# A change to a kernel

A Trainium2 kernel in raw Bass for eight cores. Each change is traced through the code before it is run; then its result is given, and at the end why.

## The inputs

From the reference program:

~~~python
kernel_name = 'mk_seq_preln_d1_jaxref_2048_523892'
def setup_inputs(seed: int = 0):
    np.random.seed(seed)
    _w = jnp.asarray
    def _L0_attn_setup():
        import jax, jax.numpy as jnp
        import numpy as np
        DIM = 2048
        N_HEAD = 16
        HEAD_DIM = DIM // N_HEAD
        key = jax.random.key(seed)
        k1, k2, k3 = jax.random.split(key, 3)
        B, N = (8, 4096)
        x = jax.random.normal(k1, (B, N, DIM), dtype=jnp.float32)
        w_qkv = jax.random.normal(k2, (3 * DIM, DIM), dtype=jnp.float32) * DIM ** (-0.5)
        w_proj = jax.random.normal(k3, (DIM, DIM), dtype=jnp.float32) * DIM ** (-0.5)
        return {'x': x, 'w_qkv': w_qkv, 'w_proj': w_proj}
    _L0_attn_in = _L0_attn_setup()
    def _L0_ffn_setup():
        import jax, jax.numpy as jnp
        import numpy as np
        LHS_BITS = 8
        RHS_BITS = 8
        def fake_quant(x, bits, axes):
            qmax = 2.0 ** (bits - 1) - 1.0
            amax = jnp.max(jnp.abs(x), axis=axes, keepdims=True)
            scale = jnp.where(amax > 0, amax / qmax, jnp.ones_like(amax))
            q = jnp.clip(jnp.round(x / scale), -qmax, qmax) * scale
            return x + jax.lax.stop_gradient(q - x)
        key = jax.random.key(seed)
        k1, k2, k3 = jax.random.split(key, 3)
        B, S, D, F = (4, 2048, 2048, 2048)
        x = jax.random.normal(k1, (B, S, D), dtype=jnp.float32)
        kernel = jax.random.normal(k2, (D, F), dtype=jnp.float32) * (1.0 / np.sqrt(D))
        bias = jax.random.normal(k3, (F,), dtype=jnp.float32) * 0.02
        return {'x': x, 'kernel': kernel, 'bias': bias}
    _L0_ffn_in = _L0_ffn_setup()
    _d = {
        "L0_attn_x": _L0_attn_in["x"],
        "L0_attn_w_qkv": _L0_attn_in["w_qkv"],
        "L0_attn_w_proj": _L0_attn_in["w_proj"],
        "L0_ffn_kernel": _L0_ffn_in["kernel"],
        "L0_ffn_bias": _L0_ffn_in["bias"],
    }
    _x0 = _d["L0_attn_x"]
    _d["L0_attn_x"] = jax.random.normal(jax.random.fold_in(jax.random.key(seed), 1), (1, 8192, 2048), dtype=_x0.dtype)
    del _x0
    return _d
~~~

## The kernel

This version passes the check below. Parts that the changes do not touch are left out, as marked.

~~~python
import numpy as np
import ml_dtypes
import concourse.bass as bass
import concourse.mybir as mybir
from concourse.bass_utils import run_bass_kernel_spmd
BF = ml_dtypes.bfloat16
F32 = mybir.dt.float32
BF16 = mybir.dt.bfloat16
F16 = mybir.dt.float16
I16 = mybir.dt.int16
I8 = mybir.dt.int8
AF = mybir.ActivationFunctionType
# ... lines 13 to 15 left out
NT, NC, NE, NG = 8, 16, 48, 32
# ... lines 17 to 21 left out
NW, NX = 6, 4
HEADE, SE0, NP = 4, 6, 18
TAILE = NE - SE0 - 2 * NP
VT = 6
JOBS = ([(e, 0) for e in range(HEADE)] + [(e, 1) for e in range(HEADE)]
# ... lines 27 to 29 left out
NJ = len(JOBS)
JIDX = {jb: j for j, jb in enumerate(JOBS)}
NH = 2 * SE0
NQ = NJ - TAILE
# ... lines 34 to 36 left out
YORD = ([(k, u) for u in range(4) for k in range(2)]
        + [(k, u) for k in range(2, NT) for u in range(4)])
YIDX = {ku: y for y, ku in enumerate(YORD)}
L0, LP = P0 + 5, 6
# ... lines 41 to 43 left out
def _qbank(j):
    if j >= NQ:
        return SLOTB[(j - NQ) % 3]
# ... lines 47 to 49 left out
QBANK = [_qbank(j) for j in range(NJ)]
QPREV = [max([i for i in range(j) if QBANK[i] == QBANK[j]], default=None)
         for j in range(NJ)]
# ... lines 53 to 60 left out
def prod(p, m):
    if p == 0 and m in (2, 5):
        return 1 if m == 2 else 2
    if m in (2, 5):
        return 7 * p - 5 + (4 if m == 2 else 5)
    o = {1: 1, 4: 2, 3: 3, 7: 6, 6: 7}[m]
    if p == NP - 1 and m in (7, 6):
        o -= 2
    return 2 + 7 * p + o
def panel_steps(p):
    return (0, 1) if p < 2 else (1 + (p % 3 == 0) + (p % 6 == 1), 1)
def build_program():
    nc = bass.Bass("TRN2", target_bir_lowering=False,
                   dynamic_dma_scratch_size=8192)
    d_xatt = nc.dram_tensor("x_att", [NL, D], F32, kind="ExternalInput").ap()
    d_xres = nc.dram_tensor("x_res", [NL, D], F32, kind="ExternalInput").ap()
    d_wqkv = nc.dram_tensor("wqkv", [128 * NE, D], F32, kind="ExternalInput").ap()
    d_wp = nc.dram_tensor("wp", [512, 8192], F32, kind="ExternalInput").ap()
# ... lines 79 to 84 stand in the diff
    d_ks = nc.dram_tensor("ks_spill", [1, D], F32).ap()
    d_bq = nc.dram_tensor("bq_spill", [1, D], F32).ap()
    BASE = 8448
    def A(name, shape, dt, offset):
        return nc.alloc_sbuf_tensor_at(name, shape, dt, offset=BASE + offset)
    aT = A("aT", [128, 16384], F16, offset=0)
    qT = A("qT", [128, 16384], BF16, offset=32768)
    kT = A("kT", [128, 16384], BF16, offset=65536)
    vT = A("vT", [128, 16384], BF16, offset=98304)
    wpq = [A(f"wpq{u}", [128, 8192], BF16,
             offset=131072 + 16384 * u if u < 3 else 188416) for u in range(4)]
    wqb = [A(f"wqb{i}", [128, 2048], BF16,
             offset=180224 + 4096 * i if i < NW else 98304 + 4096 * (i - NW))
           for i in range(NW + NX)]
    sA = {m: A(f"sA{m}", [128, 4096], F16, offset=o)
          for m, o in ((1, 131072), (6, 139264), (7, 147456))}
    wS = {m: A(f"wS{m}", [128, 1024], BF16, offset=o)
          for m, o in ((2, 155648), (5, 157696), (6, 159744), (7, 161792),
                       (1, 208896))}
    part = [A(f"part{i}", [128, 512], F32, offset=216800 + 2048 * i)
            for i in range(2)]
    Ebuf = [A(f"Ebuf{i}", [128, 512], BF16, offset=204800 + 1024 * i)
            for i in range(2)]
# ... lines 108 to 113 stand in the diff
              offset=(131072 + 8192 * t) if t < 6 else (65536 + 8192 * (t - 6)))
            for t in range(NT)]
    abuf = [A(f"abuf{i}", [128, 2048], F16, offset=81920 + 4096 * i)
            for i in range(4)]
    wkf = [A(f"wkf{i}", [128, 2048], F32, offset=163840 + 8192 * i)
           for i in range(2)]
    kqr = [A(f"kqr{i}", [128, 2048], I8, offset=212704 + 2048 * i)
           for i in range(2)]
    bia = A("bia", [128, 2048], F32, offset=65536)
    kM = A("kM", [128, 128], F32, offset=204800)
    kMT = A("kMT", [128, 128], F32, offset=205312)
    kE = A("kE", [128, 256], F32, offset=205824)
    kRow = A("kRow", [128, 256], F32, offset=206848)
    kSm = A("kSm", [128, 32], F32, offset=207872)
    hst = A("hst", [128, 256], F32, offset=204800)
    sT = qT
    xqT = A("xqT", [128, 16384], BF16, offset=32768)
    yI = A("yI", [128, 16384], I16, offset=32768)
    xr = A("xr", [128, 16384], F32, offset=65536)
    kq = [A(f"kq{u}", [128, 8192], BF16,
            offset=16384 if u == 0 else 131072 + 16384 * (u - 1))
          for u in range(4)]
    V8 = [A(f"V8{i}", [128, 2048], BF16, offset=4096 * i) for i in range(2)]
    zb = A("zb", [128, 2048], F32, offset=8192)
    qx = A("qx", [128, 2048], BF16, offset=180224)
    bqb = A("bqb", [128, 2048], F32, offset=0)
    ksb = A("ksb", [128, 2048], F32, offset=212704)
    tt = [A(f"tt{i}", [128, 2048], F32, offset=184320 + 8192 * i)
# ... lines 142 to 153 left out
    C_MV2 = [196 + 2 * t for t in range(8)]
    C_NMU = [212 + t for t in range(8)]
    C_RS2 = [220 + t for t in range(8)]
    C_AM = [228 + t for t in range(8)]
    C_SC = [287 + t for t in range(8)]
    C_RR = [244 + t for t in range(8)]
    C_SX = [252 + t for t in range(8)]
    C_YM = [260, 262]
    C_SY = [268 + t for t in range(8)]
    C_RY = [276 + t for t in range(8)]
    C_EPS = 284
# ... lines 165 to 170 stand in the diff
            sems[name] = nc.semaphore(name).__enter__()
            cnt[name] = 0
        return sems[name]
    def inc(instr, name, k=1):
        h = S_(name)
        instr.then_inc(h, k)
        cnt[name] += k
        return (name, cnt[name])
    def wt(eng, handle):
        eng.wait_ge(S_(handle[0]), handle[1])
    def xr_half(b, h):
        c0 = 8192 * h + 1024 * b
        return xr[:, c0:c0 + 1024]
    def xr_quarter(b, u):
        c0 = 8192 * (u // 2) + 1024 * b + 512 * (u % 2)
# ... lines 186 to 195 left out
    def qkv_dst(e, h):
        T = (qT, kT, vT)[e // 16]
# ... lines 198 to 208 left out
    def piece_cols(t):
        c0 = 96 + 32 * (t - VT)
# ... lines 211 to 220 left out
    def w_half(p, i, h):
        return wqb[wslot(pair_cols(p)[i])][:, 1024 * h:1024 * (h + 1)]
# ... lines 223 to 225 left out
    def wait_job_evac(eng, j):
        if j % 2 == 0:
            eng.wait_ge(S_("qEvV"), j // 2 + 1)
        else:
            eng.wait_ge(S_("qEvS"), j // 2 + 1)
    with nc.Block() as blk:
        @blk.sync
        def _(sync):
            for t in range(NT):
                inc(sync.dma_start(xbuf[t][:, :],
                                   d_xatt[128 * t:128 * (t + 1), :]),
                    f"xL{t}", 16)
                if t == 0:
# ... lines 239 to 244 stand in the diff
                "bL", 16)
            for ft in range(NC):
                if ft == 1:
                    sync.wait_ge(S_("bQ"), 1)
                    inc(sync.dma_start(d_bq[:, :], bia[0:1, :]), "bSt", 16)
                sync.wait_ge(S_("kQ"), ft + 1)
                if ft + 2 < NC:
                    inc(sync.dma_start(
                        wkf[ft % 2][:, :],
                        d_wk[128 * (ft + 2):128 * (ft + 3), :]),
                        f"kL{ft % 2}", 16)
                u, f4 = ft // 4, ft % 4
                inc(sync.dma_start(
                    d_kq[128 * u:128 * (u + 1), 2048 * f4:2048 * (f4 + 1)],
# ... lines 259 to 285 stand in the diff
                    sync.wait_ge(S_("yRg"), 1)
# ... lines 287 to 300 stand in the diff
                "bqL", 16)
# ... lines 302 to 317 stand in the diff
                sync.wait_ge(S_("yRq"), i + 1)
                inc(sync.dma_start(
                    d_out[128 * k:128 * (k + 1), c0:c1],
                    xr_cols(k, c0, c1)), "oS", 16)
            sync.wait_ge(S_("oS"), 16 * (NT + 4))
        @blk.gpsimd
        def _(g):
            def wq_load(e):
                inc(g.dma_start(wqb[wslot(e)][:, :],
                                d_wqkv[128 * e:128 * (e + 1), :]),
                    f"wL{wslot(e)}", 16)
# ... lines 329 to 345 left out
                h = inc(g.tensor_tensor(rs, m2[:, :, 1],
                                        cc(C_NHALF).broadcast_to([128, 4]),
                                        ALU.pow), "aRs4")
                wt(g, h)
                inc(g.tensor_tensor(nb, m2[:, :, 0], rs, ALU.mult), "aRs4")
            def w_sums(p):
                wait_pair_loaded(g, p)
                if p >= 1:
                    g.wait_ge(S_("sMM"), prod(p - 1, 5))
                inc(g.tensor_tensor(wS[2][:, :], w_half(p, 1, 0), w_half(p, 1, 1),
# ... lines 356 to 361 stand in the diff
                    g.wait_ge(S_("kSp1"), 128)
                    g.wait_ge(S_("qMM"), NJ)
                else:
                    g.wait_ge(S_("pMM"), 28 + u)
                inc(g.dma_start(kq[u][:, :], d_kq[128 * u:128 * (u + 1), :],
                                max_dma_last_dim=2048), f"kqL{u}", 16)
            g.wait_ge(S_("vNh"), 1)
            rstd(0)
            for e in range(NW):
                if e < 5:
# ... lines 372 to 379 left out
                wq_load(e)
            for e in range(2):
                g.wait_ge(S_("qMM"), JIDX[(e, 1)] + 1)
                wq_load(e + NW + NX)
            w_sums(0)
            for e in range(2, NW):
                g.wait_ge(S_("qMM"), JIDX[(e, 1)] + 1)
                wq_load(e + NW + NX)
            for p in range(1, NP + 1):
                if p < NP:
# ... lines 390 to 397 stand in the diff
            g.wait_ge(S_("sMM"), prod(NP - 1, 1))
            wp_load(0, 0)
            wp_load(0, 1)
            g.wait_ge(S_("sMM"), prod(NP - 1, 6))
            wp_load(0, 2)
            wp_load(0, 3)
            for i in range(4):
                wp_load(1, i)
            g.wait_ge(S_("kQ"), NC - 1)
            wp_load(2, 0)
# ... lines 408 to 416 left out
            for n in range(NG):
# ... lines 418 to 426 left out
            for y in range(4 * (NT - 1)):
# ... lines 428 to 430 left out
                inc(g.tensor_tensor(tt[k % 3][:, cs], tt[k % 3][:, cs], bqb[:, cs],
                                    ALU.add), "yB")
            k = NT - 2
# ... lines 434 to 438 left out
            inc(g.tensor_tensor(h1, h1, tt[k % 3][:, 1024:2048], ALU.add), "yRg")
        @blk.scalar
        def _(s):
# ... lines 442 to 445 left out
            def norm4(t):
                s.wait_ge(S_("aRs4"), 2 * (t - VT) + 2)
# ... lines 448 to 453 left out
            def at_evac(t):
                s.wait_ge(S_("aT"), 2 * t + 2)
                src = pH[1][:, :].rearrange("p (c n) -> p c n", c=8)
                inc(s.copy(at_dst(t, 1), src), "aEvS")
            def q_evac(j):
                e, h = JOBS[j]
                s.wait_ge(S_("qMM"), j + 1)
                if e < 16:
                    inc(s.activation(qkv_dst(e, h), qkv_src(j), AF.Copy,
                                     scale=SCALE), "qEvS" if j % 2 else "qEvV")
                else:
                    inc(s.copy(qkv_dst(e, h), qkv_src(j)), "qEvS")
            def c_early(p):
# ... lines 467 to 470 left out
                s.wait_ge(S_("sMM"), prod(p, 4))
                inc(s.activation(qkv_dst(e2, 0), bank_src(st + 1), AF.Copy,
                                 scale=pair_scale(p)), "sC21")
                s.wait_ge(S_("sMM"), prod(p, 3))
                inc(s.activation(qkv_dst(e1, 1), bank_src(st + 2), AF.Copy,
                                 scale=pair_scale(p)), "sC12")
            def m2_copy(p):
                s.wait_ge(S_("sMM"), prod(p, 2))
                if p >= 2:
                    s.wait_ge(S_("sC22"), p - 1)
# ... lines 481 to 491 left out
                inc(i, "sEx")
            def mask(g):
                if g == 0:
                    s.wait_ge(S_("cN"), 16)
                    s.wait_ge(S_("sT"), NP)
                if g == 1:
                    s.wait_ge(S_("sC11"), NP)
                if g >= 2:
                    s.wait_ge(S_("sEx"), g - 1)
                inc(s.copy(pF[3 + g % 2].rearrange("p (j n) -> p j n", j=4),
# ... lines 502 to 514 stand in the diff
                    s.wait_ge(S_("lMu"), b + 1)
                    if b >= 1:
                        s.wait_ge(S_("lQ"), 2 * b)
                inc(s.activation(zb[:, cs], xr_half(b, h), AF.Identity,
                                 bias=cc(C_NMU[b])), "lC")
            def l_rstd(b):
                h = inc(s.activation(cc(C_RS2[b]), cc(C_MV2[b] + 1), AF.Ln,
                                     bias=cc(C_EPS)), "sS")
                wt(s, h)
                inc(s.activation(cc(C_RS2[b]), cc(C_RS2[b]), AF.Exp,
                                 scale=-0.5), "lRs")
# ... lines 526 to 554 left out
            for p in range(NP):
                c_early(p)
                if p + 1 < NP:
                    m2_copy(p + 1)
            for j in range(NH + 1, NQ, 2):
                q_evac(j)
                if j >= NQ - 3:
                    mask((j - NQ + 3) // 2)
            for sl in range(NS + 2):
                if 1 <= sl <= TAILE and (NQ + sl - 1) % 2 == 1:
                    q_evac(NQ + sl - 1)
                b, r = (sl - L0) // LP, (sl - L0) % LP
                if 0 <= b < NT:
                    if r < 2:
                        l_center(b, r)
                    if 3 <= r < 5:
# ... lines 571 to 576 stand in the diff
                    xres_load(sl // 4)
                if sl + 2 < NG:
                    mask(sl + 2)
                if 0 <= b < NT and r == 0:
                    l_rstd(b)
                r = sl - Y0 - 5
                if r in (3, 4):
                    y_round(r - 3)
                if r >= 8 and r % 4 == 0 and r // 4 < NT - 1:
                    y_round(r // 4)
            k = NT - 1
            s.wait_ge(S_("yS"), NT)
            for c0, c1 in LASTC[1:]:
                cs = slice(c0, c1)
                inc(s.activation(y_int(k)[:, cs], tt[k % 3][:, cs], AF.Relu,
                                 scale=cc(C_RY[k])), "yQ")
        @blk.vector
        def _(v):
            def stats(t):
# ... lines 596 to 604 left out
                inc(v.tensor_scalar(cc(C_MV[t] + 1), cc(C_MV[t] + 1), EPS, None,
                                    ALU.add), "aVar")
# ... lines 607 to 614 left out
            def stats4(t):
# ... lines 616 to 636 left out
                h1 = inc(v.tensor_scalar(m2[0:32, :, 1], m2[0:32, :, 1], EPS, None,
                                         ALU.add), "vS")
# ... lines 639 to 644 left out
            def x_transp(t):
                for i in range(4):
                    v.wait_ge(S_("aN4"), 4 * (t - VT) + i + 1)
                    inc(v.transpose(piece_dst(t, i),
                                    abuf[t % 4][:, 512 * i:512 * (i + 1)]), "aTd")
            def at_evac(t, both=False):
                v.wait_ge(S_("aT"), 2 * t + 1)
                src = pH[0][:, :].rearrange("p (c n) -> p c n", c=8)
                inc(v.tensor_copy(at_dst(t, 0), src), "aEvV")
                if both:
                    v.wait_ge(S_("aT"), 2 * t + 2)
                    src = pH[1][:, :].rearrange("p (c n) -> p c n", c=8)
                    inc(v.tensor_copy(at_dst(t, 1), src), "aEvS")
            def q_evac(j):
                e, h = JOBS[j]
                v.wait_ge(S_("qMM"), j + 1)
                if e < 16:
                    inc(v.tensor_scalar(qkv_dst(e, h), qkv_src(j), SCALE, None,
                                        ALU.mult), "qEvV")
                else:
                    inc(v.tensor_copy(qkv_dst(e, h), qkv_src(j)), "qEvV")
# ... lines 666 to 670 left out
            def bias_quant():
# ... lines 672 to 677 left out
                h = inc(v.tensor_scalar(bia[:, :], bia[:, :],
                                        cc(C_KR), MAGIC, ALU.mult, ALU.add),
# ... lines 680 to 737 left out
            def x_sum(m):
# ... lines 739 to 743 left out
                out, i0, i1, op = {
                    1: (sA[1][:, :], a11, a22, ALU.add),
                    6: (sA[6][:, :], a11, a12, ALU.add),
                    7: (sA[7][:, :], a21, a22, ALU.add),
                    4: (a21, a21, a11, ALU.subtract),
                    3: (a12, a12, a22, ALU.subtract)}[m]
                inc(v.tensor_tensor(out, i0, i1, op), "vSx")
            def x_back(h):
                a11, a21, a12, a22 = (aT[:, 4096 * i:4096 * (i + 1)]
                                      for i in range(4))
                v.wait_ge(S_("sMM"), prod(NP - 1, 3 if h else 4))
                if h:
                    inc(v.tensor_tensor(a12, a12, a22, ALU.add), "vXb")
                else:
                    inc(v.tensor_tensor(a21, a21, a11, ALU.add), "vXb")
            def w_diffs(p):
# ... lines 760 to 767 stand in the diff
                                    ALU.subtract), "wSd")
            def m5_add(p):
                v.wait_ge(S_("sMM"), prod(p, 5))
                v.wait_ge(S_("sE2"), p + 1)
                inc(v.scalar_tensor_tensor(
                    part[p % 2][:, :], pF[3 * (p % 2) + 2][:, :], pair_scale(p),
                    part[p % 2][:, :], ALU.mult, ALU.add), "sWp")
            def m1_sub(p):
                v.wait_ge(S_("sMM"), prod(p, 1))
                v.wait_ge(S_("sWp"), p + 1)
                inc(v.scalar_tensor_tensor(
                    part[p % 2][:, :], pF[3 * (p % 2)][:, :], pair_scale(p),
                    part[p % 2][:, :], ALU.mult, ALU.subtract), "sT")
            def c_late(p, i):
                e1, e2 = pair_cols(p)
                if i == 0:
                    if e1 == 16:
                        v.wait_ge(S_("bSt"), 16)
                    v.wait_ge(S_("sMM"), prod(p, 7))
                    v.wait_ge(S_("sT"), p + 1)
                    inc(v.scalar_tensor_tensor(
                        qkv_dst(e1, 0), bank_src(3 * (p % 2) + 1), pair_scale(p),
                        part_src(p), ALU.mult, ALU.add), "sC11")
                else:
                    v.wait_ge(S_("sMM"), prod(p, 6))
                    inc(v.scalar_tensor_tensor(
                        qkv_dst(e2, 1), bank_src(3 * (p % 2) + 2), pair_scale(p),
                        part_src(p), ALU.mult, ALU.add), "sC22")
# ... lines 796 to 800 left out
                    ALU.max, negate=True), "vMx")
            def a_recip(g):
                v.wait_ge(S_("sEx"), g + 1)
                if g >= 2:
                    v.wait_ge(S_("gNm"), g - 1)
                inc(v.reciprocal(cc(C_RD[g % 2], 4), cc(C_DEN[g % 2], 4)),
                    "vRc")
            def a_transp(g):
                v.wait_ge(S_("gNm"), g + 1)
                if g == 0:
                    v.wait_ge(S_("kRs"), 16 * NC)
# ... lines 812 to 817 stand in the diff
                    v.wait_ge(S_(f"xrL{b}"), 16)
                xq4 = xr_quarter(b, u)
                h = inc(v.tensor_tensor(xq4, pF[SLOTB[(P0 + 4 * b + u) % 3]][:, :], xq4,
                                        ALU.add), "pEv")
                wt(v, h)
                return inc(v.bn_stats(cc(C_BN2[b % 2] + 6 * u, 6), xq4), "vS")
            def l_mean(b, h):
                wt(v, h)
                h = inc(v.bn_aggr(cc(C_MV2[b], 2), cc(C_BN2[b % 2], 24)), "vS")
                wt(v, h)
                inc(v.tensor_scalar(cc(C_NMU[b]), cc(C_MV2[b]), -1.0, None,
# ... lines 829 to 834 left out
            def l_scale(b, h0, h1):
                wt(v, h0)
                wt(v, h1)
                h = inc(v.tensor_tensor(cc(C_AM[b]), cc(C_AM[b]),
                                        cc(C_AM[b] + 8), ALU.max), "vS")
                wt(v, h)
                scale_of(cc(C_AM[b]), cc(C_SC[b]), cc(C_RR[b]), "lR")
                v.wait_ge(S_("lRs"), b + 1)
                inc(v.tensor_tensor(cc(C_SX[b]), cc(C_SC[b]), cc(C_RS2[b]),
                                    ALU.mult), "lSx")
# ... lines 845 to 852 stand in the diff
                y = YIDX[(k, u)]
                v.wait_ge(S_("yMM"), y + 1)
                if u == 0:
                    v.wait_ge(S_("lSx"), k + 1)
                if k == 0 and u == 0:
                    v.wait_ge(S_("ksL"), 16)
                cs = slice(512 * u, 512 * (u + 1))
                return inc(v.scalar_tensor_tensor(
                    tt[k % 3][:, cs], pF[y % 4][:, :], cc(C_SX[k]),
                    ksb[:, cs], ALU.mult, ALU.mult), "yEv")
            def y_bias(h, cs):
                wt(v, h)
                t7 = tt[(NT - 1) % 3][:, cs]
                return inc(v.tensor_tensor(t7, t7, bqb[:, cs], ALU.add), "vS")
# ... lines 867 to 872 left out
            def y_add_half(k):
                v.wait_ge(S_("yZ"), k + 1)
                h0 = xr_half(k, 0)
                inc(v.scalar_tensor_tensor(h0, y_int(k)[:, 0:1024], cc(C_SY[k]), h0,
                                           ALU.mult, ALU.add), "yR")
            def y_add(k):
                v.wait_ge(S_("yZ"), k + 1)
                inc(v.scalar_tensor_tensor(xr_tile(k), halves(y_int(k)),
                                           cc(C_SY[k]), xr_tile(k), ALU.mult,
                                           ALU.add), "yR")
# ... lines 883 to 904 left out
            v.wait_ge(S_("qEvV"), 2)
# ... lines 906 to 914 left out
            for p in range(NP):
# ... lines 916 to 921 left out
                if p + 1 < NP:
# ... lines 923 to 933 left out
            for j in range(NH, NQ):
# ... lines 935 to 939 left out
            for sl in range(NS + 1):
                if sl < NG:
                    row_max(sl)
                if 1 <= sl <= NG:
                    a_transp(sl - 1)
                f = sl - 1
                if 0 <= f < TAILE and (NQ + f) % 2 == 0:
                    q_evac(NQ + f)
                if P0 <= f < Y0:
                    b, u = (f - P0) // 4, (f - P0) % 4
# ... lines 950 to 955 stand in the diff
                    if f > Y0 and YORD[f - Y0 - 1][1] == 3:
                        y_scale(YORD[f - Y0 - 1][0])
                    if k == NT - 1:
                        h_ev = y_bias(h_ev, slice(512 * u, 512 * (u + 1)))
                    if k == NT - 1 and u >= 1:
                        if u == 1:
                            wt(v, h_ev)
                            h_y0 = inc(v.reduce_max(
                                cc(C_YM[k % 2] + 1), tt[k % 3][:, 0:1024], AX.X),
                                "vS")
# ... lines 966 to 970 left out
                if sl < NG:
                    a_recip(sl)
                b, r = (sl - L0) // LP, (sl - L0) % LP
                if 0 <= b < NT:
                    if r == 1:
                        h_l0 = l_max(b, 0)
                    elif r == 2:
                        l_scale(b, h_l0, l_max(b, 1))
                    elif r >= 4:
                        l_quant(b, r - 4)
                r = sl - Y0 - 7
                if r in (3, 4):
                    y_add(r - 3)
                if r >= 8 and r % 4 == 0 and r // 4 < NT - 2:
                    y_add(r // 4)
                if sl == NS - 2:
                    y_add_half(NT - 2)
            k = NT - 1
            for h2, (f0, f1) in enumerate(LASTF):
# ... lines 990 to 996 left out
                v.wait_ge(S_("yMM"), 4 * NT + h2)
# ... lines 998 to 1011 left out
            for i, (c0, c1) in enumerate(LASTC):
# ... lines 1013 to 1020 left out
                inc(v.scalar_tensor_tensor(xp, y_int(k)[:, c0:c1], cc(C_SY[k]), xp,
                                           ALU.mult, ALU.add), "yRq")
        @blk.tensor
        def _(tn):
            def a_transpose(t):
                tn.wait_ge(S_("aN"), t + 1)
                for hb in range(2):
                    if t >= 1:
                        tn.wait_ge(S_("aEvV" if hb == 0 else "aEvS"), t)
                    for j in range(8):
                        c = 8 * hb + j
                        tr = tn.transpose(pH[hb][:, 128 * j:128 * (j + 1)],
                                          abuf[t % 4][:, 128 * c:128 * (c + 1)],
                                          ident[:, :])
                    inc(tr, "aT")
            def q_part(j, c0, c1):
                e, h = JOBS[j]
                if c0 == 0:
# ... lines 1039 to 1042 left out
                    if j == NH:
                        tn.wait_ge(S_("sT"), NP - 1)
                    elif j == NH + 1:
                        tn.wait_ge(S_("sC11"), NP - 1)
                    elif j == NH + 2:
                        tn.wait_ge(S_("sC22"), NP - 1)
                    elif j == NQ + 2:
                        tn.wait_ge(S_("sC22"), NP)
                for c in range(c0, c1):
                    if c == NC // 2 and j in (NH, NQ):
# ... lines 1053 to 1060 left out
            def q_tiles(j, t0, t1, a=0, b=NC):
# ... lines 1062 to 1065 left out
                if 4 * h + t1 <= VT:
                    tn.wait_ge(S_("aEvV"), 4 * h + t1)
                    tn.wait_ge(S_("aEvS"), 4 * h + t1)
                else:
                    tn.wait_ge(S_("aTd"), 4 * (4 * h + t1 - VT))
# ... lines 1071 to 1076 left out
                if t1 == 4 and b == NC:
                    inc(mm, "qMM")
            def product(p, m):
                st = 3 * (p % 2)
                a11, x4, x3, a22 = (aT[:, 4096 * i:4096 * (i + 1)]
                                    for i in range(4))
                w, x, bank = {
                    2: (wS[2][:, :], a11, st + 1), 5: (wS[5][:, :], a22, st + 2),
                    1: (wS[1][:, :], sA[1][:, :], st),
                    4: (w_half(p, 1, 1), x4, st + 1),
                    3: (w_half(p, 0, 0), x3, st + 2),
# ... lines 1088 to 1106 stand in the diff
                        wait_job_evac(tn, (5, 11)[p])
                        tn.wait_ge(S_("vSx"), 1)
                elif m == 4:
                    wait_pair_loaded(tn, p)
                    tn.wait_ge(S_("sE2"), p + 1)
                    if p == 0:
                        tn.wait_ge(S_("vSx"), 4)
                elif m == 3:
                    tn.wait_ge(S_("sWp"), p + 1)
# ... lines 1116 to 1122 stand in the diff
                first = m in (2, 5, 1)
                for c in range(NC // 2):
                    mm = tn.matmul(pF[bank][:, :], w[:, 128 * c:128 * (c + 1)],
                                   x[:, 512 * c:512 * (c + 1)],
                                   start=first and c == 0, stop=c == NC // 2 - 1,
                                   skip_group_check=not first)
                inc(mm, "sMM")
            def scores(g):
                if g == 0:
                    tn.wait_ge(S_("qEvV"), NQ // 2)
                    tn.wait_ge(S_("qEvS"), NQ // 2)
                    tn.wait_ge(S_("sC11"), NP)
                    tn.wait_ge(S_("sC21"), NP)
                if g == 16:
                    tn.wait_ge(S_("qEvV"), NJ // 2)
                    tn.wait_ge(S_("qEvS"), NJ // 2)
                    tn.wait_ge(S_("sC12"), NP)
                    tn.wait_ge(S_("sC22"), NP)
                tn.wait_ge(S_("sMk"), g + 1)
                for j in range(4):
                    out = pF[3 + g % 2][:, 128 * j:128 * (j + 1)]
                    c0 = 512 * g + 128 * j
# ... lines 1145 to 1154 stand in the diff
                    cs = slice(128 * j, 128 * (j + 1))
                    c0 = 512 * (g % 4) + 128 * j
                    mm = tn.matmul(pF[2][:, cs],
                                   V8[(g // 4) % 2][:, c0:c0 + 128],
                                   aTT[g % 2][:, cs], start=True, stop=True)
                inc(mm, "tO")
            def p_part(b, u, c0, c1):
                f = P0 + 4 * b + u
                if c0 == 0:
                    if u == 0:
                        tn.wait_ge(S_("sSt"), 4 * b + 3)
                    if b == 0:
                        tn.wait_ge(S_(f"wpL{u}"), 64)
                    if f - 3 < P0:
                        wait_job_evac(tn, NQ + f - 3)
                    else:
                        tn.wait_ge(S_("pEv"), f - 3 - P0 + 1)
                for m in range(c0, c1):
                    if u == 0 and m == 12:
                        tn.wait_ge(S_("sSt"), 4 * b + 4)
                    mm = tn.matmul(pF[SLOTB[f % 3]][:, :],
                                   sT[:, 2048 * b + 128 * m:
                                      2048 * b + 128 * (m + 1)],
                                   wpq[u][:, 512 * m:512 * (m + 1)],
                                   start=(m == 0), stop=(m == NC - 1))
                if c1 == NC:
                    inc(mm, "pMM")
            def y_part(k, u, c0, c1):
# ... lines 1183 to 1189 stand in the diff
                        tn.wait_ge(S_("pEv"), 32)
                    if y == 0:
                        tn.wait_ge(S_("pEv"), 31)
                        tn.wait_ge(S_("sSt"), NG)
                        tn.wait_ge(S_("sEx"), NG)
                    if y >= 4:
                        tn.wait_ge(S_("yEv"), y - 3)
                w = kq[u].rearrange("p (f c n) -> p c f n", f=4, c=NC, n=128)
                for c in range(c0, c1):
                    mm = tn.matmul(pF[y % 4][:, :],
                                   xqT[:, 2048 * k + 128 * c:
# ... lines 1201 to 1205 left out
            def y_last():
                k, u = NT - 1, 3
                w = kq[u].rearrange("p (f c n) -> p c f n", f=4, c=NC, n=128)
                for h, (f0, f1) in enumerate(LASTF):
                    if h == 0:
                        tn.wait_ge(S_("yEv"), 4 * NT - 4)
                    elif h == 1:
                        tn.wait_ge(S_("sEx"), NG)
                    else:
                        tn.wait_ge(S_("pEv"), 32)
                    for c in range(NC):
                        mm = tn.matmul(pF[3 + h][:, 0:128 * (f1 - f0)],
                                       xqT[:, 2048 * k + 128 * c:
# ... lines 1219 to 1261 left out
            for p in range(NP):
# ... lines 1263 to 1265 left out
                if p + 1 < NP:
                    product(p + 1, 2)
                    product(p + 1, 5)
                product(p, 7)
                product(p, 6)
            for j in range(NH, NQ):
                q_part(j, 0, NC)
            for sl in range(NS):
                if 1 <= sl < NG:
                    scores(sl)
                for half in range(2):
# ... lines 1277 to 1282 stand in the diff
                        p_part((sl - P0) // 4, (sl - P0) % 4, c0, c1)
                    elif sl < NS - 1:
                        y_part(*YORD[sl - Y0], c0, c1)
                    elif half == 0:
                        y_last()
                    if half == 1 and 2 <= sl <= NG + 1:
                        av(sl - 2)
    return nc
_CACHE = {}
def _host_inputs(L0_attn_x, L0_attn_w_qkv, L0_attn_w_proj, L0_ffn_kernel,
                 L0_ffn_bias):
    x = np.ascontiguousarray(np.asarray(L0_attn_x, dtype=np.float32)[0])
    Wqkv = np.asarray(L0_attn_w_qkv, dtype=np.float32)
    Wqkv = np.ascontiguousarray(
        Wqkv.reshape(NE, 128, 4, NC, 32).transpose(0, 2, 4, 3, 1)).reshape(128 * NE, D)
    Wp = np.asarray(L0_attn_w_proj, dtype=np.float32).reshape(4, 512, NC, 128)
    Wp = np.ascontiguousarray(Wp.transpose(0, 3, 2, 1)).reshape(512, 8192)
    Wk = np.asarray(L0_ffn_kernel, dtype=np.float32).reshape(NC, 128, NC, 128)
    Wk = np.ascontiguousarray(Wk.transpose(2, 1, 3, 0)).reshape(D, D)
# ... lines 1302 to 1307 stand in the diff
    neg = m.astype(BF)
    a2 = np.arange(2)
    a4 = np.arange(4)
    a8 = np.arange(8)
    a16 = np.arange(16)
    toks = (128 * a8[:, None, None] + a16[None, :, None]
            + 16 * a8[None, None, :]).reshape(-1)
    in_maps, rows_all = [], []
    for k in range(8):
        rows = (a16[None, None, :, None] * 512 + 64 * k
                + 8 * a8[:, None, None, None] + 2 * a4[None, :, None, None]
                + a2[None, None, None, :]).reshape(-1)
        rows_all.append(rows)
        xa = x[1024 * k + toks]
        xa = np.concatenate([
            xa[:128 * VT].reshape(128 * VT, 4, NC, 32).transpose(0, 2, 1, 3).reshape(
                128 * VT, D),
            xa[128 * VT:].reshape(NT - VT, 4, 32, 4, 512).transpose(
                0, 3, 2, 1, 4).reshape(128 * (NT - VT), D)])
        in_maps.append({
# ... lines 1328 to 1334 stand in the diff
    in_maps, rows_all = _host_inputs(L0_attn_x, L0_attn_w_qkv, L0_attn_w_proj,
                                     L0_ffn_kernel, L0_ffn_bias)
    if "p" not in _CACHE:
        _CACHE["p"] = build_program()
    res = run_bass_kernel_spmd(_CACHE["p"], in_maps, core_ids=list(range(8)))
    out = np.empty((1, 8192, 2048), dtype=np.float32)
    for k in range(8):
        out[0, rows_all[k]] = res.results[k]["out"]
    return out
~~~

## The check

Each version is built for the chip and then run in the instruction-level simulator with its race detector on. The run must end, and the outputs must be finite and agree with the reference within bounds. A version can fail by a data race, a semaphore race, a deadlock, NaN or inf, wrong values, a read of memory that it has not written, or a refusal by the build. The simulator fills memory that was never written with NaN and refuses most reads of bytes that still belong to an earlier tile.

## Change 1, to the kernel above

~~~diff
--- before.py
+++ after.py
@@ -79,6 +79,7 @@
     d_wk = nc.dram_tensor("wk", [D, D], F32, kind="ExternalInput").ap()
     d_bias = nc.dram_tensor("bias", [1, D], F32, kind="ExternalInput").ap()
     d_ident = nc.dram_tensor("ident", [128, 128], F16, kind="ExternalInput").ap()
+    d_idb = nc.dram_tensor("idb", [128, 128], BF16, kind="ExternalInput").ap()
     d_neg = nc.dram_tensor("neg", [128, 128], BF16, kind="ExternalInput").ap()
     d_out = nc.dram_tensor("out", [NL, D], F32, kind="ExternalOutput").ap()
     d_kq = nc.dram_tensor("kq_spill", [512, 8192], I8).ap()
@@ -108,6 +109,7 @@
     aTT = [A(f"aTT{i}", [128, 512], BF16, offset=206848 + 1024 * i)
            for i in range(2)]
     ident = A("ident", [128, 128], F16, offset=210944)
+    idb = A("idb", [128, 128], BF16, offset=210944)
     neg = A("neg", [128, 128], BF16, offset=211200)
     cols = A("cols", [128, 312], F32, offset=211456)
     xbuf = [A(f"xbuf{t}", [128, 2048], F32,
@@ -165,6 +167,8 @@
     C_NHALF = 285
     pF = [nc.alloc_psum_tensor(f"pF{i}", [128, 512], F32) for i in range(6)]
     pH = [nc.alloc_psum_tensor(f"pH{i}", [128, 1024], F16) for i in range(2)]
+    pV = pH[0][:, :].bitcast(BF16)
+    pL = pH[1][:, :].bitcast(BF16)
     sems, cnt = {}, {}
     def S_(name):
         if name not in sems:
@@ -239,6 +243,7 @@
                     inc(sync.dma_start(ident[:, :], d_ident[:, :]), "cL", 16)
             inc(sync.dma_start(neg[:, :], d_neg[:, :]), "cN", 16)
             sync.wait_ge(S_("qMM"), 8)
+            inc(sync.dma_start(idb[:, :], d_idb[:, :]), "cI", 16)
             inc(sync.dma_start(wkf[0][:, :], d_wk[0:128, :]), "kL0", 16)
             inc(sync.dma_start(wkf[1][:, :], d_wk[128:256, :]), "kL1", 16)
             inc(sync.dma_start(bia[:, :], d_bias.partition_broadcast(128)),
@@ -259,27 +264,6 @@
                     kqr[ft % 2][:, :]), f"kSp{ft % 2}", 16)
                 inc(sync.dma_start(d_ks[:, 128 * ft:128 * (ft + 1)],
                                    kRow[0:1, 0:128]), "kRs", 16)
-            def v_transpose(b):
-                if b == 0:
-                    sync.wait_ge(S_("qEvV"), NQ // 2)
-                    sync.wait_ge(S_("qEvS"), NQ // 2)
-                    sync.wait_ge(S_("sC11"), NP)
-                    sync.wait_ge(S_("sC21"), NP)
-                elif b == 4:
-                    sync.wait_ge(S_("qEvV"), NJ // 2)
-                    sync.wait_ge(S_("qEvS"), NJ // 2)
-                    sync.wait_ge(S_("sC12"), NP)
-                    sync.wait_ge(S_("sC22"), NP)
-                if b >= 2:
-                    sync.wait_ge(S_("tO"), 4 * b - 4)
-                inc(sync.dma_start_transpose(
-                    V8[b % 2].rearrange("p (c n) -> p c n", c=NC),
-                    vT[:, 2048 * b:2048 * (b + 1)]), f"vT{b}", 16)
-            def l_transpose(b):
-                sync.wait_ge(S_("lQ"), 2 * b + 2)
-                inc(sync.dma_start_transpose(
-                    xqT[:, 2048 * b:2048 * (b + 1)].rearrange(
-                        "p (c n) -> p c n", c=NC), qx[:, :]), f"lT{b}", 16)
             def out_store(k):
                 sync.wait_ge(S_("yR"), k + 1)
                 if k == NT - 2:
@@ -287,14 +271,6 @@
                 inc(sync.dma_start(
                     d_out[128 * k:128 * (k + 1), :].rearrange(
                         "p (h c) -> p h c", h=2), xr_tile(k)), "oS", 16)
-            for b in range(5):
-                v_transpose(b)
-            l_transpose(0)
-            v_transpose(5)
-            v_transpose(6)
-            l_transpose(1)
-            v_transpose(7)
-            l_transpose(2)
             sync.wait_ge(S_("tO"), NG)
             sync.wait_ge(S_("bSt"), 16)
             inc(sync.dma_start(bqb[:, :], d_bq.partition_broadcast(128)),
@@ -302,16 +278,7 @@
             sync.wait_ge(S_("kRs"), 16 * NC)
             inc(sync.dma_start(ksb[:, :], d_ks.partition_broadcast(128)),
                 "ksL", 16)
-            l_transpose(3)
-            l_transpose(4)
-            out_store(0)
-            l_transpose(5)
-            out_store(1)
-            l_transpose(6)
-            out_store(2)
-            out_store(3)
-            l_transpose(7)
-            for k in range(4, NT - 1):
+            for k in range(NT - 1):
                 out_store(k)
             k = NT - 1
             for i, (c0, c1) in enumerate(LASTC):
@@ -356,6 +323,10 @@
                                     ALU.add), "wSg")
                 inc(g.tensor_tensor(wS[5][:, :], w_half(p, 0, 0), w_half(p, 0, 1),
                                     ALU.add), "wSg")
+                if p >= 1:
+                    g.wait_ge(S_("sMM"), prod(p - 1, 1))
+                inc(g.tensor_tensor(wS[1][:, :], w_half(p, 0, 0), w_half(p, 1, 1),
+                                    ALU.add), "wSg")
             def kq_load(u):
                 if u == 0:
                     g.wait_ge(S_("kSp0"), 128)
@@ -390,8 +361,8 @@
                     w_sums(p)
                 e = NW + NX + NW + 2 * (p - 3)
                 if p >= 3 and e < NE:
-                    g.wait_ge(S_("wSg"), 2 * p)
-                    g.wait_ge(S_("wSd"), 3 * p)
+                    g.wait_ge(S_("wSg"), 3 * p)
+                    g.wait_ge(S_("wSd"), 2 * p)
                     g.wait_ge(S_("sMM"), prod(p - 1, 3))
                     wq_load(e)
                     wq_load(e + 1)
@@ -502,13 +473,16 @@
                            neg[:, :].unsqueeze(1).broadcast_to([128, 4, 128])), "sMk")
             def xres_load(b):
                 s.wait_ge(S_("tS"), 4 * b + 4)
-                s.wait_ge(S_(f"vT{b}"), 16)
+                s.wait_ge(S_("vP"), 2 * b + 2)
                 inc(s.dma_start(
                     xr_tile(b), d_xres[128 * b:128 * (b + 1), :].rearrange(
                         "p (h c) -> p h c", h=2)), f"xrL{b}", 16)
             def st_evac(g):
                 s.wait_ge(S_("tO"), g + 1)
                 inc(s.copy(sT[:, 512 * g:512 * (g + 1)], pF[2][:, :]), "sSt")
+            def lt_evac(n):
+                s.wait_ge(S_("lT"), n + 1)
+                inc(s.copy(xqT[:, 1024 * n:1024 * (n + 1)], pL), "lE")
             def l_center(b, h):
                 cs = slice(1024 * h, 1024 * (h + 1))
                 if h == 0:
@@ -571,6 +545,9 @@
                         l_round(b, r - 3)
                 if sl < NG:
                     exps(sl)
+                b2, r2 = (sl - L0 - 6) // LP, (sl - L0 - 6) % LP
+                if 0 <= b2 < NT and r2 < 2:
+                    lt_evac(2 * b2 + r2)
                 if 2 <= sl < NG + 2:
                     st_evac(sl - 2)
                 if sl < NG and sl % 4 == 3:
@@ -760,8 +737,6 @@
                 wait_pair_loaded(v, p)
                 if p >= 1:
                     v.wait_ge(S_("sMM"), prod(p - 1, 6))
-                inc(v.tensor_tensor(wS[1][:, :], w_half(p, 0, 0), w_half(p, 1, 1),
-                                    ALU.add), "wSd")
                 inc(v.tensor_tensor(wS[6][:, :], w_half(p, 1, 0), w_half(p, 0, 0),
                                     ALU.subtract), "wSd")
                 inc(v.tensor_tensor(wS[7][:, :], w_half(p, 0, 1), w_half(p, 1, 1),
@@ -812,6 +787,13 @@
                 if g >= 2:
                     v.wait_ge(S_("tO"), g - 1)
                 inc(v.transpose(aTT[g % 2][:, :], Ebuf[g % 2][:, :]), "vTr")
+            def v8_evac(m):
+                v.wait_ge(S_("vP"), m + 1)
+                if m >= 4:
+                    v.wait_ge(S_("tO"), 2 * m - 6)
+                inc(v.tensor_copy(
+                    V8[(m // 2) % 2][:, 1024 * (m % 2):1024 * (m % 2) + 1024],
+                    pV), "vE")
             def p_evac(b, u):
                 v.wait_ge(S_("pMM"), 4 * b + u + 1)
                 if u == 0:
@@ -845,8 +827,8 @@
             def l_quant(b, h):
                 cs = slice(1024 * h, 1024 * (h + 1))
                 v.wait_ge(S_("lZ"), 2 * b + h + 1)
-                if b >= 1 and h == 0:
-                    v.wait_ge(S_(f"lT{b - 1}"), 16)
+                if b >= 1:
+                    v.wait_ge(S_("lT"), 2 * b - 1 + h)
                 inc(v.tensor_scalar(qx[:, cs], zb[:, cs], MAGIC, None,
                                     ALU.subtract), "lQ")
             def y_evac(k, u):
@@ -950,6 +932,8 @@
                     h_bn = p_evac(b, u)
                     if u == 3:
                         l_mean(b, h_bn)
+                if sl < NG and sl % 2 == 1:
+                    v8_evac(sl // 2)
                 if Y0 <= f < NS - 1:
                     k, u = YORD[f - Y0]
                     h_ev = y_evac(k, u)
@@ -1088,19 +1072,19 @@
                     7: (wS[7][:, :], sA[7][:, :], st + 1),
                     6: (wS[6][:, :], sA[6][:, :], st + 2)}[m]
                 if m == 2:
-                    tn.wait_ge(S_("wSg"), 2 * p + 1)
+                    tn.wait_ge(S_("wSg"), 3 * p + 1)
                     if p >= 2:
                         tn.wait_ge(S_("sC11"), p - 1)
                     else:
                         wait_job_evac(tn, (6, 9)[p])
                 elif m == 5:
-                    tn.wait_ge(S_("wSg"), 2 * p + 2)
+                    tn.wait_ge(S_("wSg"), 3 * p + 2)
                     if p >= 2:
                         tn.wait_ge(S_("sC22"), p - 1)
                     else:
                         wait_job_evac(tn, (7, 10)[p])
                 elif m == 1:
-                    tn.wait_ge(S_("wSd"), 3 * p + 1)
+                    tn.wait_ge(S_("wSg"), 3 * p + 3)
                     if p >= 2:
                         tn.wait_ge(S_("sT"), p - 1)
                     else:
@@ -1116,7 +1100,7 @@
                     if p == 0:
                         tn.wait_ge(S_("vSx"), 5)
                 elif m == 7:
-                    tn.wait_ge(S_("wSd"), 3 * p + 3)
+                    tn.wait_ge(S_("wSd"), 2 * p + 2)
                     tn.wait_ge(S_("sC21"), p + 1)
                 else:
                     tn.wait_ge(S_("sC12"), p + 1)
@@ -1145,10 +1129,30 @@
                     mm = tn.matmul(out, qT[:, c0:c0 + 128], kT[:, c0:c0 + 128],
                                    start=False, stop=True, skip_group_check=True)
                 inc(mm, "tS")
+            def v_transpose(m):
+                if m == 0:
+                    tn.wait_ge(S_("cI"), 16)
+                    tn.wait_ge(S_("aEvV"), VT)
+                else:
+                    tn.wait_ge(S_("vE"), m)
+                for j in range(8):
+                    c0 = 1024 * m + 128 * j
+                    tr = tn.transpose(pV[:, 128 * j:128 * (j + 1)],
+                                      vT[:, c0:c0 + 128], idb[:, :])
+                inc(tr, "vP")
+            def l_transpose(n):
+                tn.wait_ge(S_("lQ"), n + 1)
+                if n >= 1:
+                    tn.wait_ge(S_("lE"), n)
+                for j in range(8):
+                    c0 = 1024 * (n % 2) + 128 * j
+                    tr = tn.transpose(pL[:, 128 * j:128 * (j + 1)],
+                                      qx[:, c0:c0 + 128], idb[:, :])
+                inc(tr, "lT")
             def av(g):
                 tn.wait_ge(S_("vTr"), g + 1)
-                if g % 4 == 0:
-                    tn.wait_ge(S_(f"vT{g // 4}"), 16)
+                if g % 2 == 0:
+                    tn.wait_ge(S_("vE"), g // 2 + 1)
                 if g >= 1:
                     tn.wait_ge(S_("sSt"), g)
                 for j in range(4):
@@ -1183,7 +1187,7 @@
                 y = YIDX[(k, u)]
                 if c0 == 0:
                     if u == 0:
-                        tn.wait_ge(S_(f"lT{k}"), 16)
+                        tn.wait_ge(S_("lE"), 2 * k + 2)
                     if k == 0:
                         tn.wait_ge(S_(f"kqL{u}"), 16)
                     if y == 1:
@@ -1277,6 +1281,11 @@
                     c0, c1 = 8 * half, 8 * half + 8
                     if sl == 0 and half == 1:
                         scores(0)
+                    if half == 1 and sl < NG and sl % 2 == 1:
+                        v_transpose(sl // 2)
+                    b2, r2 = (sl - L0 - 5) // LP, (sl - L0 - 5) % LP
+                    if half == 1 and 0 <= b2 < NT and r2 < 2:
+                        l_transpose(2 * b2 + r2)
                     if sl < P0:
                         q_part(NQ + sl, c0, c1)
                     elif sl < Y0:
@@ -1302,6 +1311,7 @@
     biasr = np.ascontiguousarray(
         np.asarray(L0_ffn_bias, dtype=np.float32).reshape(1, D))
     ident = np.eye(128, dtype=np.float16)
+    idb = np.eye(128).astype(BF)
     m = np.full((128, 128), -1e30, dtype=np.float32)
     tok = 2 * (np.arange(128) // 32) + np.arange(128) % 2
     m[tok[:, None] == tok[None, :]] = 0.0
@@ -1328,7 +1338,7 @@
             "x_att": np.ascontiguousarray(xa),
             "x_res": np.ascontiguousarray(x[rows]),
             "wqkv": Wqkv, "wp": Wp, "wk": Wk, "bias": biasr,
-            "ident": ident, "neg": neg,
+            "ident": ident, "idb": idb, "neg": neg,
         })
     return in_maps, rows_all
 def kernel(L0_attn_x, L0_attn_w_qkv, L0_attn_w_proj, L0_ffn_kernel, L0_ffn_bias):
~~~

### Trace

1. Hunks in order.
- New DRAM input `idb` (bf16 identity); SBUF `idb` at offset 210944, the same bytes as `ident`.
- `pV`, `pL`: bf16 bitcasts of `pH[0]`, `pH[1]`.
- Sync: `idb` load on `cI`; all DMA transposes removed, with their waits; `out_store` runs for 0..6 in one loop.
- GpSimd: `w_sums` now also writes `wS[1]`; `wSg` becomes 3 per panel, `wSd` 2.
- Scalar: `xres_load` waits `vP`; new `lt_evac` writes `xqT` from `pL`, inc `lE`.
- Vector: `w_diffs` loses `wS[1]`; new `v8_evac` (`vE`); `l_quant` waits `lT` per half.
- Tensor: new wait counts in `product`; new `v_transpose` (`vP`) and `l_transpose` (`lT`); `av` waits `vE`; `y_part` waits `lE`.
- Host: `idb` built and passed.

2. `idb` over `ident`. Does a late `ident` read meet the load? The load follows `sync.wait_ge(S_("qMM"), 8)`. The first eight jobs are e=0..3 with h=0 and h=1. A job with h=1 goes through `4 * h + t1 <= VT`, so it needs `aEvV` and `aEvS` up to 6, meaning all six `a_transpose` calls have finished. The Trainium skill (TensorE) has matmuls start and complete in program order, so `qMM`≥8 covers every printed reader of `ident`. The size is 128×2 = 256 bytes, ending at 211200 where `neg` starts. First use is behind `tn.wait_ge(S_("cI"), 16)`. Closed.

3. Legality of the transposes. Inputs `vT` and `qx` are bf16, `idb` is bf16 and the outputs are bf16 views. Each output is 128 adjacent columns starting at 128j, an even run on a 4-byte boundary. The Trainium skill (PSUM) says a 2-byte transpose then puts each element at its own address. Eight blocks fill 1024×2 = 2048 bytes, exactly one bank. Evacuation is by VectorE and ScalarE reads of PSUM, allowed at any dtype, into SBUF. Legal.

4. Are the banks free? `pH` is read by `at_evac`. `v_transpose(0)` waits `aEvV`≥VT. `l_transpose(0)` has no such wait for `pH[1]`; however the tensor queue already waited `aEvS`≥6 in `q_tiles`. In the slot loop, scores use `pF[3 + g % 2]`, `av` uses `pF[2]`, and p and y parts use `pF`. The bank map is partly left out, but `pF` has six banks and the printed users in that phase stay inside it. Closed as far as printed.

5. V contents. The block transpose gives out[q, 128j+i] = vT[i, c0+q], the same arrangement as `"p (c n) -> p c n"`, with m covering half of one b. Who has written `vT` before m=0? The removed waits were `qEvV`, `qEvS` ≥NQ//2, `sC11`, `sC21`. They also stand in `scores(0)`, issued at sl=0; `v_transpose(0)` is at sl=1. For b=4 (m=8, sl=17) the other four stand in `scores(16)` at sl=16. Both come earlier in the same queue. Closed.

6. V8 slots. `v8_evac(m)` writes half m%2 of `V8[(m//2)%2]`. The old tenant is m−4, read by `av(2m-8)` and `av(2m-7)`; `tO`≥2m−6 covers both. For m=4 that is tO≥2, for m=15 tO≥24. `av(g)` at even g waits `vE`≥g//2+1, and odd g uses the same m. V8 lies on bytes 0..8191, which is a11 of `aT`. Do tail jobs still read it? The six tail jobs have h=1, whose token half is a12/a22 from byte 16384. All h=0 reads precede `vP` in the tensor queue. Closed.

7. Reuse of `pV`: `v_transpose(m)` waits `vE`≥m, `v8_evac(m)` waits `vP`≥m+1. Strict alternation, so no bank conflict.

8. `xres_load(b)` overwrites kT and vT columns 2048b..2048b+2047 (`xr` starts at 65536, second half at 98304). It waits `tS` 4b+4 and `vP` 2b+2, that is m=2b and 2b+1 finished. b=0: vP≥2; b=7: vP≥16. Sixteen transposes exist (odd sl below 32). Closed.

9. Deadlock around V? At sl=4b+3 scalar waits tensor's m=2b+1 in half 1 of the same sl. Tensor needs `vE`≥2b+1, from vector at sl=4b+1, and mask(sl), issued by scalar at sl−2. Vector at sl waits `vP` from tensor's sl; tensor before that point needs only earlier vector slots (`pEv` of f−3). `av(sl-2)` needs `vTr` from vector sl−1. No cycle.

10. L path. Taking P0 as TAILE=6 (its line is left out; JOBS' tail is slotted at sl<P0), L0=11. `l_quant(b,h)` is at vector sl=15+6b+h, `l_transpose(2b+h)` at tensor 16+6b+h, `lt_evac` at scalar 17+6b+h. Tensor for n=2b+1 at 17+6b waits `lE`≥2b+1, issued by scalar in the same sl after `l_center(b+1,0)` and `exps(sl)`. `exps(17)` needs `row_max(17)`, which needs `scores(17)`, issued at the start of tensor sl=17. `l_center(b+1,0)` needs `lQ`≥2b+2, from vector sl=16+6b. That vector slot needs tensor sl=15+6b. Late case b=5: tensor sl=47 waits for scalar 47, which passed `y_round(0)` at 46, needing vector 46 and tensor 45. `y_round` at 47 comes after `lt_evac`. No cycle; the offsets shift together if P0 differs.

11. `qx` reuse: `l_quant(b,h)` waits `lT`≥2b−1+h. For h=0 that covers n=2b−2, for h=1 n=2b−1: exactly the previous reader of each half. `pL` reuse is held by `lE`≥n. Closed.

12. `xqT` shares bytes with `sT`. Does `lt_evac(2b)` overwrite `sT` still read by `p_part(b,·)`? `lQ` for b follows `p_evac(b,3)`, which follows `pMM` of all four parts; `lT` is after `lQ`. `y_part(k,0)` waits `lE`≥2k+2, both halves; other u follow in queue order, including k=1, u=0 at y=1. Last: lE≥16 for k=7 at sl=Y0+28, well after scalar's last evacuation at sl=60. Closed.

13. `wS[1]` on GpSimd. The overwrite waits `prod(p-1,1)`; the only reader is M1. Reads use both columns of the pair after `wait_pair_loaded(g, p)`. M1 waits `wSg`≥3p+3, M2 3p+1, M5 3p+2, M7 `wSd`≥2p+2 (M6 follows M7 in queue). p=0: 3,1,2,2; p=17: 54,52,53,36, matching 3·18 and 2·18. `wq_load` at p waits `wSg`≥3p, `wSd`≥2p, both covering panel p−1, the one being replaced (p=3 loads columns 16 and 17). Cycle? `product(p-1,1)` needs only the finished `w_sums(p-1)`. Bytes 208896..210943 belong to no other printed buffer. Closed.

14. Sync afterwards. `bqb` covers V8, still after `tO`≥NG, which includes every V8 read. `ksb` covers `kqr` and `part`; the `tO` and `kRs` waits before it stay, and no removed wait named `kSp`. The removed `lQ` waits guarded only the transposes. `out_store(k)` keeps `yR`, and the `oS` count is unchanged. Closed.

15. Weighing. No fault was found. The riskiest new access is the `lt_evac` write over `sT`, closed by `tn.wait_ge(S_("lQ"), n + 1)` following `pMM`; next is the load over `ident`, closed by `qMM`≥8. Residual doubt lies in left-out bank and slot helpers. The forecast is a pass.

Verdict before the run: it passes the check (chance of passing: 87 in 100).

### Result

The version passed the check. It also gave the right result on a Trainium2 chip.

## Why change 1 passed

A near version deadlocked:

~~~text
DeadlockException: Deadlock detected!
simulate(): machine quiescent with 5 timeline(s) still parked — deadlock:
  Core 0: PE waits for ACT, ACT waits for PE.
  Core 0: PE is stuck at I-5588 (EventSemaphore, just before kernel.py:1149): lE (Sem193) is 0 and must be >= 1. ACT I-1048 (TensorCopy, kernel.py:485) would add 1, but comes 8 instructions after I-1040, where ACT is stuck; 15 more instructions would add to it.
  Core 0: ACT is stuck at I-1040 (EventSemaphore, just before kernel.py:482): tO (Sem121) is 15 and must be >= 16. PE I-5610 (Matmult, kernel.py:1161) would add 1, but comes 22 instructions after I-5588, where PE is stuck; 16 more instructions would add to it.
[cut]
~~~

From that version to this one:

~~~diff
--- before.py
+++ after.py
@@ -546,4 +546,7 @@
                 if sl < NG:
                     exps(sl)
+                b2, r2 = (sl - L0 - 6) // LP, (sl - L0 - 6) % LP
+                if 0 <= b2 < NT and r2 < 2:
+                    lt_evac(2 * b2 + r2)
                 if 2 <= sl < NG + 2:
                     st_evac(sl - 2)
@@ -554,7 +557,4 @@
                 if 0 <= b < NT and r == 0:
                     l_rstd(b)
-                b2, r2 = (sl - L0 - 6) // LP, (sl - L0 - 6) % LP
-                if 0 <= b2 < NT and r2 < 2:
-                    lt_evac(2 * b2 + r2)
                 r = sl - Y0 - 5
                 if r in (3, 4):
~~~

The riskiest place is tensor slot 17. There `l_transpose(1)` waits `tn.wait_ge(S_("lE"), n)` with n=1, because `pL` must first be emptied by `lt_evac(0)`. In the same slot, `av(15)`, which raises `tO` to 16, is issued after that wait. On the scalar side, `st_evac(15)` at slot 17 waits `tO` ≥ 16. So scalar must issue `lt_evac(0)` before `st_evac(15)`. This version does: the block `if 0 <= b2 < NT and r2 < 2: lt_evac(2 * b2 + r2)` stands right after `exps(sl)` and ahead of `st_evac(sl - 2)`. What precedes it, `exps(17)` and `l_center(1, 0)`, needs nothing that tensor issues after its parked wait.

The near version has the same block further down, after `l_rstd`. Its message shows the cycle: PE parked with `lE` 0, needing 1, and ACT parked with `tO` 15, needing 16. Each increment stands behind the other engine's wait: I-1048 comes 8 instructions after I-1040, and I-5610 comes 22 after I-5588. The two hunks move only this block.

The deciding rule comes from the code and the message: each engine issues its stream in order and stops at an unmet wait. This version passed in the simulator and separately gave the right result on the chip.

The trace in hindsight. The forecast was right. Step 10 decided it: it put `lE` "in the same sl after `l_center(b+1,0)` and `exps(sl)`", though it never named `st_evac(15)`, the wait that must come later.

Step 13 is false in "needs only the finished `w_sums(p-1)`": `product` with m=1 also waits `sT` or, for p below 2, `wait_job_evac` and `vSx`. None of the waits printed there needs the `wS[1]` write being checked, so its conclusion stands.

Step 9 is likewise false in "needs only earlier vector slots": ahead of `v_transpose` the tensor queue also waits on scalar, for `sMk` in `scores` and for `sSt` in `av`. Those counts come from scalar slots before the `xres_load` in question, so its conclusion stands. Step 10's "That vector slot needs tensor sl=15+6b" is incomplete: by its own reading of `row_max`, vector slot 16 also needs `scores(16)` from tensor slot 16, which is still ahead of the parked wait.

Step 10 took P0=6 from a left-out line; the message's `tO` 16 beside `lE` 1 agrees with L0=11. Its `row_max` waits, step 6's tail jobs and step 4's bank map also rest on left-out lines; the pass shows only that they caused no fault in the simulator.

To carry over. When a transpose moves onto the tensor queue and its evacuation onto another in-order engine, check in each shared slot that the evacuation is issued before any wait on work that the tensor queue issues after its own wait for that evacuation.
